# A change to a kernel

A Trainium2 kernel in Tile for eight cores. Each change is traced through the code before it is run; then its result is given, and at the end why.

## The inputs

From the reference program:

~~~python
kernel_name = 'mk_flamingo_gated_d1_seqx_r2_8c6eb8'
~~~

The reference program's inputs, by name, type and shape, before any split over the cores:

~~~text
x: bfloat16 [8, 512, 512]
ctx_1024: bfloat16 [8, 77, 512]
g_xattn: bfloat16 [1]
g_ffn: bfloat16 [1]
L0_xattn_Wk: bfloat16 [512, 512]
L0_xattn_Wv: bfloat16 [512, 512]
L0_xattn_bv: bfloat16 [512]
L0_xattn_Wq: bfloat16 [512, 512]
L0_xattn_bq: bfloat16 [512]
L0_xattn_Wo: bfloat16 [512, 512]
L0_xattn_bo: bfloat16 [512]
L0_ffn_w_gate: bfloat16 [1408, 512]
L0_ffn_w_up: bfloat16 [1408, 512]
L0_ffn_w_down: bfloat16 [512, 1408]
~~~

## The kernel

This version passes the check below. Lines that stand in the diff are not repeated here, as marked.

~~~python
# ... lines 1 to 6 stand in the diff
BF = mybir.dt.bfloat16
F32 = mybir.dt.float32
I16 = mybir.dt.int16
ENG = mybir.EngineType
CORES = ("core_a", "core_b", "hbm")
D = 512
I = 1408
T = 77
IR = I // 8
# ... lines 16 to 24 stand in the diff
        "ctx_1024": (CORES, None, None),
        "L0_ffn_w_gate": (CORES, None),
        "L0_ffn_w_up": (CORES, None),
        "L0_ffn_w_down": (CORES, None),
    }
class Plan:
# ... lines 31 to 37 stand in the diff
            deps.append(self.keys[k][0])
        for k in w:
            wr, rd = self.keys.get(k, (None, []))
            deps += ([wr] if wr is not None else []) + rd
        i = len(self.ops)
        for k in w:
            self.keys[k] = (i, [])
# ... lines 45 to 53 stand in the diff
            for d in o["deps"]:
                succ[d].append(i)
        prio = [0.0] * len(ops)
# ... lines 57 to 63 stand in the diff
        pool = {c: [0.0] * n for c, n in self.slots.items()}
        held = {}
        for o in ops:
            for k in o["rel"]:
                held[k] = [None, held.get(k, [None, 0, 0.0])[1] + 1, 0.0]
        done = 0
        order = []
        while done < len(ops):
            best = []
            for i, rt in ready.items():
                o = ops[i]
                est = max(rt, free.get(o["eng"], 0.0))
                if o["acq"]:
                    c = o["acq"][0]
                    if not pool[c]:
                        continue
                    est = max(est, min(pool[c]))
# ... lines 81 to 88 stand in the diff
                c, k = o["acq"]
                pool[c].remove(min(pool[c]))
                held[k][0] = c
            o["fn"]()
            order.append((est, o["eng"], i))
            fin = est + o["dur"]
            free[o["eng"]] = fin
            end[i] = fin + o["lat"]
            for k in o["rel"]:
                h = held[k]
                h[1] -= 1
                h[2] = max(h[2], fin + self.HOP)
                if not h[1]:
                    pool[h[0]].append(h[2])
            for j in succ[i]:
                left[j] -= 1
                if not left[j]:
                    ready[j] = max([ops[j]["at"]] + [end[d] + (0.13 if ops[d]["eng"] == ops[j]["eng"] and ops[j]["eng"] != "PE" else self.HOP if ops[d]["eng"] != ops[j]["eng"] else 0.0) for d in ops[j]["deps"]])
            done += 1
        return order
def kernel(tc, ins, outs):
    nc = tc.nc
    v, a, g, pe, sp = nc.vector, nc.scalar, nc.gpsimd, nc.tensor, nc.sync
    x, ctx, out = ins["x"], ins["ctx_1024"], outs[0]
    Wk, Wv, Wq, Wo = (ins["L0_xattn_W" + k] for k in "kvqo")
    bv, bq, bo = (ins["L0_xattn_b" + k] for k in "vqo")
    wg, wu, wd = (ins["L0_ffn_w_" + k] for k in ("gate", "up", "down"))
    es = ExitStack()
    with es:
        es.enter_context(nc.allow_low_precision("bf16 intermediates"))
        cst = es.enter_context(tc.sbuf_pool(name="cst", bufs=1))
        wk = es.enter_context(tc.sbuf_pool(name="wk", bufs=4))
        psB = es.enter_context(tc.psum_pool(name="psB", bufs=1))
        def st(shape, dt, name):
            return cst.tile(shape, dt, name=name)
        wgu = [st([128, 8, 4, n], BF, f"wgu{j}") for j, n in enumerate(WN)]
        wdT = st([128, 8, 11, 64], BF, "wdT")
        every = [st([128, 8, 512], BF, f"every{t}") for t in range(4)]
        mine = [st([128, 512], BF, f"mine{t}") for t in range(4)]
        gu_s = [st([128, 4, n], BF, f"gu_s{j}") for j, n in enumerate(WN)]
        wd_s = st([128, 11, 64], BF, "wd_s")
        xs = st([128, 4, 512], BF, "xs")
        draw = st([128, 704], BF, "draw")
        dp = st([128, 704], BF, "dp")
        dq = st([128, 768], BF, "dq")
        ident = st([128, 128], BF, "ident")
        ones = st([1, 128], BF, "ones")
        mhalf = st([128, 4], F32, "mhalf")
        gat = st([1, 2], BF, "gat")
        tg = st([128, 2], F32, "tg")
        Vb = st([T, 512], BF, "Vb")
        pT = [st([T, 128], BF, f"pT{t}") for t in range(4)]
        x1 = [st([128, 512], BF, f"x1_{t}") for t in range(4)]
# ... lines 142 to 157 stand in the diff
        bk = st([128, 80], F32, "bk")
        xT = [st([128, 4, 128], BF, f"xT{t}") for t in range(4)]
        wT = [st([128, 4, 512], BF, f"wT{k}") for k in range(2)]
        vT = st([128, 4, 80], BF, "vT")
        var = st([128, 4, 2], F32, "var")
        rstd = st([128, 4], F32, "rstd")
        cc = es.enter_context(
            tc.collective(
                replica_groups=[list(range(8))],
                shared_outs=[w[:] for w in wgu] + [wdT[:]] + [e[:] for e in every],
                sems=8,
            )
        )
# ... lines 171 to 176 stand in the diff
        es.callback(sx.close)
        psC = []
        P = Plan({"tr": 2, "trA": 2, "sm": 2, "mm": 1, "dn": 1, "g": 1, "u": 1, "hb": 4})
        op = P.op
        tl = {}
        arrive = {}
        clock = [1.05]
        def load(eng, key, dst, src, kb_):
            eng.dma_start(out=dst, in_=src)
            clock[0] += kb_ / 335.0
# ... lines 187 to 208 stand in the diff
        v.memset(warm[:], 0.0)
        hot = psB.tile([128, 512], F32, name="dn")
        for _ in range(30):
# ... lines 212 to 223 stand in the diff
            use_a = cls == "trA"
# ... lines 225 to 231 stand in the diff
            for (eng, dur, fn), dk in zip(evacs, dst_keys):
                j = op(eng, dur, (lambda fn=fn: fn(tl[key])), r=key, w=dk, rel=key, t=t, after=last)
                last = [j]
                if use_a:
                    a_ops.append(j)
        psA_turn, a_ops = [], []
        copy = {"ACT": a.copy, "DVE": v.tensor_copy}
        def tr_block(src, src_key, dst, dst_key, eng, cls=None, t=0, pe_dur=0.43):
            def emit_pe(tp):
# ... lines 241 to 270 stand in the diff
            am, sc, inv = st([128, NB], F32, k + "am"), st([128, NB], BF, k + "sc"), st([128, NB], BF, k + "inv")
            op("DVE", 0.6 if NB == 32 else 0.8, lambda: amax16(am[:], raw.rearrange("p (b e) -> p b e", e=16)), r=raw_key, w=k + "am")
# ... lines 273 to 290 stand in the diff
            tr_block(wks[:, t, :], "wks", kT[:, :, t * 128:(t + 1) * 128], f"kT{t}", "ACT")
        def tr_ctx(tp):
            for c in range(4):
                pe.transpose(tp[:, c, 0:T], cs[:, c * 128:(c + 1) * 128], ident[0:T, 0:T])
        transposed(["cs"], T, tr_ctx, ["cT"], [("DVE", 0.23, lambda tp: v.tensor_copy(cT[:, :, 0:T], tp[:, :, 0:T]))], 0.3)
        small("kp", ["cT", "kT0", "kT1", "kT2", "kT3"], lambda p: mm4(p, kT, cT), 1.0, [("DVE", 0.39, lambda p: v.tensor_copy(kb[:, :, 0:T], p[:, :, 0:T]), [], ["kb"])])
        def tr_bias(tp):
            pe.transpose(tp[:, 0, 0:8], brow[:], ident[0:8, 0:8])
# ... lines 299 to 329 stand in the diff
            mx, sm = st([128, n], F32, k + "mx"), st([128, n], F32, k + "sum")
            b = min(t0, 1)
            def sc_mm(p):
                for t in range(n):
                    for c in range(4):
# ... lines 335 to 341 stand in the diff
                op("ACT", 0.34, lambda t=t: a.activation(pb[:, t, 0:T], s[:, t, 0:T], AF.Exp, scale=SCALE, bias=mx[:, t:t + 1], accum_out=sm[:, t:t + 1]), r=k + "mx", w=f"{k}e{t}", t=b)
            op("DVE", 0.08, lambda: v.reciprocal(sm[:], sm[:]), r=[f"{k}e{t}" for t in range(n)], w=k + "rs", t=b)
            for t in range(n):
# ... lines 345 to 372 stand in the diff
            for j in range(5):
                pe.transpose(flat(tp)[:, j, :], dq[0:64, j * 128:(j + 1) * 128], ident[0:64, 0:64])
        def d_hi(tp):
            for k in range(5):
                pe.transpose(flat(tp)[:, k, :], dq[64:128, 64 + k * 128:192 + k * 128], ident[64:128, 64:128])
            pe.transpose(flat(tp)[:, 5:7, :], dq[:, 640:768], ident[:])
        def d_out(dst, src, r):
# ... lines 380 to 386 stand in the diff
            ("ACT", 0.2, d_out(wd_s[64:128, 5, :], lambda f: f[64:128, 6, :], slice(64, 128))),
        ], 0.3, cls="tr")
        op("POOL", 0.3, lambda: bcast(wdT[:].rearrange("p r j n -> p r (j n)"), wd_s[:].rearrange("p j n -> p (j n)"), 3, wdT[:]), r=[f"ds{i}" for i in range(4)], w="dx")
        op("DMA", 4.0, lambda: None, r="dx", w="wdT", lat=1.2)
        def x_tile(t):
            k = f"x{t}"
            m = lambda: tl[k]
            s6, mv, rb = st([128, 6], F32, k + "st"), st([128, 2], F32, k + "mv"), st([128, 1], F32, k + "rb")
            xc, mg, xq = (st([128, 512], BF, k + n) for n in ("xc", "mg", "xq"))
            am, inf = st([128, 32], F32, k + "am"), st([128, 32], F32, k + "inf")
            sc, inv = st([128, 32], BF, k + "sc"), st([128, 32], BF, k + "inv")
# ... lines 398 to 404 stand in the diff
            op("ACT", 0.57, lambda: a.activation(xc[:].rearrange("p (e b) -> p b e", e=16), m()[:].rearrange("p (b e) -> p b e", e=16), AF.Identity, scale=-1.0, bias=mv[:, 0:1]), r=[k + "m", k + "mv"], w=k + "b", t=t, rel=k)
            op("ACT", 0.48, lambda: a.copy(x1[t][:], m()[:]), r=k + "m", w=k + "x1", t=t, rel=k, after=[P.keys[k + "b"][0]])
            op("POOL", 0.15, lambda: g.tensor_scalar(rb[:], mv[:, 1:2], 36.0, 36.0 * EPS, op0=ALU.mult, op1=ALU.add), r=k + "mv", w=k + "rv", t=t)
            op("POOL", 0.51, lambda: g.tensor_tensor(rb[:], rb[:], mhalf[:, 0:1], op=ALU.pow), r=k + "rv", w=k + "rb", t=t)
            op("DVE", 0.6, lambda: amax16(am[:], xc[:].rearrange("p (e b) -> p b e", e=16)), r=k + "b", w=k + "am", t=t)
# ... lines 410 to 416 stand in the diff
        def open_c():
            sx.close()
# ... lines 419 to 425 stand in the diff
            need = (["wgu0", "wgu1"], ["wgu1", "wgu2"])
            def gu(w_, nm):
                def fn():
                    p = tl[k + nm] = psC[0].tile([128, 2, 512], F32, name=nm)
                    for bk_ in range(2):
                        r = hh * 4 + bk_ * 2
                        dst = p[:, bk_, 0:2 * IR].rearrange("p (r i) -> p r i", r=2)
                        for c in range(4):
                            for kk, (j, o, n, col) in enumerate(PARTS[w_]):
# ... lines 435 to 441 stand in the diff
            def silu():
                for nm in ("s", "y"):
                    tl[k + "_" + nm] = wk.tile([128, 704], BF, name=nm)
                tl[k + "_am"] = wk.tile([128, 44], F32, name="ham")
                tl[k + "_sc"] = wk.tile([128, 44], BF, name="hsc")
                tl[k + "_inv"] = wk.tile([128, 44], BF, name="hinv")
                a.activation(pos(b("s")), nat(tl[k + "g"]), AF.Silu)
            op("ACT", 0.64, silu, r=[k + "g", "silu"], w=k + "b", rel=k + "g", acq=("hb", k + "hb"), t=t)
            op("ACT", 0.64, lambda: a.copy(pos(b("y")), nat(tl[k + "u"])), r=[k + "u", k + "b"], w=k + "m", rel=k + "u", t=t)
            op("DVE", 0.43, lambda: v.tensor_tensor(b("s"), b("s"), b("y"), op=ALU.mult), r=[k + "b", k + "m"], w=k + "b", t=t)
            op("DVE", 0.77, lambda: amax16(b("am"), b("s").rearrange("p (e b) -> p b e", e=16)), r=k + "b", w=k + "am", t=t)
            pk = k + "am"
            op("DVE", 0.08, lambda: v.tensor_scalar(b("sc"), b("am"), 1.0 / 6.0, 1e-12, op0=ALU.mult, op1=ALU.max), r=pk, w=k + "sc", t=t)
            op("DVE", 0.34, lambda: v.reciprocal(b("inv"), b("sc")), r=k + "sc", w=k + "inv", t=t)
            def hq():
# ... lines 457 to 463 stand in the diff
                        pe.transpose(tp[:, j - j0, :], tl["hq", t][:, j * 128:(j + 1) * 128], ident[:])
                def ev(tp, j0=j0, j1=j1):
# ... lines 466 to 472 stand in the diff
                tl[k] = psB.tile([128, 512], F32, name="dn")
                pe.matmul(tl[k][:], ident[:], x1[t][:], start=True, stop=False)
            def chunks(j0, j1):
                def fn():
# ... lines 477 to 492 stand in the diff
~~~

## The check

Each version is built for the chip and then run in the instruction-level simulator with its race detector on. The run must end, and the outputs must be finite and agree with the reference within bounds. A version can fail by a data race, a semaphore race, a deadlock, NaN or inf, wrong values, a read of memory that it has not written, or a refusal by the build. The simulator fills memory that was never written with NaN and refuses most reads of bytes that still belong to an earlier tile. Tile gives a tile its slot at its first write; tiles of one tag take their slots in the order in which the code first writes them, while other ready work may be reordered; a deadlock over slots is found when the kernel is built. The race detector takes semaphore waits and drains, with what follows from them, as order. Queue order serves between TensorE's matmuls and transposes, except in the row-tile case below; on another engine it does not order a compute instruction's write after an earlier compute instruction's read, whatever the distance. It also counts as data races, when nothing orders them, two engines on one PSUM bank and 32-partition quadrant, reads included; two matmuls from different row tiles of one tiling mode into one bank and quadrant; and two Pool instructions in which different Q7 cores both read or both write the same 16 partitions, the cores being counted from each operand's start partition. A wait on an engine's compute instruction covers its earlier compute instructions. Most reads of SBUF or PSUM bytes last written under another tensor's name are refused, padding included.

## Change 1, to the kernel above

~~~diff
--- before.py
+++ after.py
@@ -1,6 +1,7 @@
 from contextlib import ExitStack
 from concourse import mybir
 from concourse.masks import make_identity
+from concourse.replica_groups import CoreAddress, get_dma_mask_from_physical, logical_to_physical_core_id
 AF = mybir.ActivationFunctionType
 ALU = mybir.AluOpType
 AX = mybir.AxisListType
@@ -16,9 +17,11 @@
 EPS = 1e-5
 SCALE = float(D) ** -0.5
 WN = (128, 128, 96)
-WENG = (("POOL", "POOL"),) * 3
-XENG = (("DVE", "DVE"), ("DVE", "DVE"), ("POOL", "POOL"), ("POOL", "POOL"))
-HENG = (("DVE", "POOL"), ("DVE", "POOL"), ("DVE", "POOL"), ("DVE", "DVE"))
+DENG = "PPPP"
+XENG = ("VVVV", "VVPP", "VVPP", "VVPP")
+DUE_GU = (0.0, 5.8, 15.2, 24.6)
+DUE_DN = (11.6, 21.0, 30.4, 34.0)
+HENG = ("VVPP", "VVPP", "VVPP", "VVVV")
 def input_shard_spec():
     return {
         "x": (CORES, None, None),
@@ -31,7 +34,7 @@
     HOP = 0.2
     def __init__(self, slots):
         self.ops, self.keys, self.slots = [], {}, slots
-    def op(self, eng, dur, fn, r=(), w=(), acq=None, rel=(), t=0, lat=0.0, after=(), at=0.0):
+    def op(self, eng, dur, fn, r=(), w=(), acq=None, rel=(), t=0, lat=0.0, after=(), at=0.0, due=None):
         r, w, rel = (tuple([k] if isinstance(k, str) else k) for k in (r, w, rel))
         deps = list(after)
         for k in r:
@@ -45,9 +48,9 @@
         for k in r:
             if k not in w:
                 self.keys[k][1].append(i)
-        self.ops.append(dict(eng=eng, dur=dur, fn=fn, deps=set(deps), acq=acq, rel=rel, t=t, lat=lat, at=at))
+        self.ops.append(dict(eng=eng, dur=dur, fn=fn, deps=set(deps), acq=acq, rel=rel, t=t, lat=lat, at=at, due=due))
         return i
-    def emit(self, bias):
+    def emit(self):
         ops = self.ops
         succ = [[] for _ in ops]
         for i, o in enumerate(ops):
@@ -57,7 +60,9 @@
         for i in reversed(range(len(ops))):
             o = ops[i]
             prio[i] = o["dur"] + o["lat"] + max((prio[j] + (0.13 if ops[j]["eng"] == o["eng"] else self.HOP) for j in succ[i]), default=0.0)
-        rank = [p - bias * o["t"] for p, o in zip(prio, ops)]
+            if o["due"] is not None:
+                prio[i] = 100.0 - o["due"]
+        rank = prio
         left = [len(o["deps"]) for o in ops]
         ready = {i: ops[i]["at"] for i in range(len(ops)) if not left[i]}
         free, end = {}, {}
@@ -81,8 +86,13 @@
                 best.append((est, i))
             assert best, "no instruction can be placed"
             e0, i0 = min(best, key=lambda b: (b[0], -rank[b[1]]))
-            i = max((b for b in best if b[0] <= e0 + 0.2 and ops[b[1]]["eng"] == ops[i0]["eng"]), key=lambda b: rank[b[1]])[1]
-            est = dict((b[1], b[0]) for b in best)[i]
+            same = [b for b in best if ops[b[1]]["eng"] == ops[i0]["eng"]]
+            est, i = max((b for b in same if b[0] <= e0 + 0.05), key=lambda b: rank[b[1]])
+            soon = [b for b in same if b[0] < est + ops[i]["dur"] and rank[b[1]] > rank[i] + 1.0]
+            if soon:
+                eh, ih = max(soon, key=lambda b: rank[b[1]])
+                fit = [b for b in same if b[0] + ops[b[1]]["dur"] <= eh + 0.1]
+                est, i = max(fit, key=lambda b: rank[b[1]]) if fit else (eh, ih)
             o = ops[i]
             del ready[i]
             if o["acq"]:
@@ -142,16 +152,13 @@
         xqT = [st([128, 4, 128], BF, f"xqT{t}") for t in range(4)]
         bor = st([1, 512], BF, "bor")
         brow = st([8, 128], BF, "brow")
-        wraw = [st([128, 512], BF, f"wraw{j}") for j in range(3)]
-        wp = [st([128, 512], BF, f"wp{j}") for j in range(3)]
+        wraw = st([128, 3, 512], BF, "wraw")
+        wp = st([128, 3, 512], BF, "wp")
         wks, wqs, wvs, wos = (st([128, 4, 512], BF, n) for n in ("wks", "wqs", "wvs", "wos"))
         cs = st([T, 512], BF, "cs")
-        cavg = st([128, 128], BF, "cavg")
         kT = st([128, 4, 512], BF, "kT")
         cT = st([128, 4, 80], BF, "cT")
         kb = st([128, 4, 80], BF, "kb")
-        Mf = st([128, 4, 80], F32, "Mf")
-        Mb = st([128, 4, 80], BF, "Mb")
         Mc = st([128, 4, 80], BF, "Mc")
         bcol = st([128, 8], BF, "bcol")
         bvf = st([128, 4], F32, "bvf")
@@ -171,6 +178,17 @@
         def bcast(dst, src, sem, acq):
             inc = cc.remote_dma_broadcast_einops(dst, src, remote_sem=cc.sems[sem], repeat="R p f -> S p R f")
             cc.wait_inc(cc.sems[sem], inc, acquire=[acq])
+        def to_rank0(dst, src, sem):
+            for arm in tc.SwitchCoreId([ENG.Pool], n=512):
+                r = arm.logical % 8
+                first = logical_to_physical_core_id(arm.logical - r, arm.node_id_4)
+                mask = lambda phys: get_dma_mask_from_physical(phys, first)
+                if r:
+                    peer = CoreAddress.from_physical(first)
+                    cc.remote_dma(dst[:, r, :], src, remote_sem=cc.sems[sem], pid=peer.pnc, routing_id=peer.rid, dma_engine_mask=mask(arm.pa.phys))
+                else:
+                    senders = [logical_to_physical_core_id(arm.logical + i, arm.node_id_4) for i in range(1, 8)]
+                    cc.wait_inc(cc.sems[sem], sum(bin(mask(p)).count("1") for p in senders), acquire=[dst])
         es.enter_context(tc.manual_schedule(engines={ENG.PE, ENG.Activation, ENG.DVE, ENG.Pool, ENG.SP}))
         sx = ExitStack()
         psA = sx.enter_context(tc.psum_pool(name="psA", bufs=1))
@@ -187,22 +205,22 @@
             op("LD", 0.0, lambda: None, w=key, at=clock[0] + 0.95)
         rows = lambda w: w[:, :].rearrange("(c p) d -> p c d", p=128)
         xrow = x[0, :, :].rearrange("(t p) d -> p t d", p=128)
-        load(sp, "wraw0", wraw[0][:], wg[0:128, :], 131)
+        load(sp, "wraw0", wraw[:, 0, :], wg[0:128, :], 131)
+        load(sp, "wraw1", wraw[0:48, 1, :], wg[128:176, :], 49)
+        load(sp, "wraw1", wraw[48:128, 1, :], wu[0:80, :], 82)
+        load(sp, "wraw2", wraw[0:96, 2, :], wu[80:176, :], 98)
         load(a, "cs", cs[:], ctx[0, :, :], 79)
         load(sp, "wks", wks[:], rows(Wk), 524)
         load(a, "brow", brow[0:4, :], bq[:].rearrange("(c p) -> c p", p=128), 5)
         load(a, "brow", brow[4:8, :], bv[:].rearrange("(c p) -> c p", p=128), 5)
         load(sp, "wqs", wqs[:], rows(Wq), 524)
-        load(sp, "wraw1", wraw[1][0:48, :], wg[128:176, :], 49)
-        load(sp, "wraw1", wraw[1][48:128, :], wu[0:80, :], 82)
-        load(sp, "xs0", xs[:, 0, :], xrow[:, 0, :], 131)
+        load(sp, "xs0", xs[:, 0:2, :], xrow[:, 0:2, :], 262)
         load(sp, "wvs", wvs[:], rows(Wv), 524)
-        load(sp, "wraw2", wraw[2][0:96, :], wu[80:176, :], 98)
         load(sp, "gat", gat[:, 0:1], ins["g_xattn"][:].unsqueeze(0), 2)
         load(sp, "gat", gat[:, 1:2], ins["g_ffn"][:].unsqueeze(0), 2)
         load(sp, "bor", bor[:], bo[:].unsqueeze(0), 2)
         load(sp, "wos", wos[:], rows(Wo), 524)
-        load(sp, "xs1", xs[:, 1:4, :], xrow[:, 1:4, :], 393)
+        load(sp, "xs1", xs[:, 2:4, :], xrow[:, 2:4, :], 262)
         load(sp, "draw", draw[0:64, :], wd[:, 0:704], 90)
         load(sp, "draw", draw[64:128, :], wd[:, 704:1408], 90)
         warm = st([128, 128], BF, "warm")
@@ -212,12 +230,11 @@
             pe.matmul(hot[:, 0:128], warm[:], warm[:], start=True, stop=True)
         a.activation(warm[0:1, 0:1], warm[0:1, 0:1], AF.Tanh)
         make_identity(nc, ident[:])
-        g.memset(wraw[2][96:128, :], 0.0)
+        g.memset(wraw[96:128, 2, :], 0.0)
         g.memset(ones[:], 1.0)
         g.memset(mhalf[:], -0.5)
-        g.memset(cavg[:], -1.0 / D)
         op("LD", 0.0, lambda: None, w="const", at=2.3)
-        def transposed(src_key, n, emit_pe, dst_keys, evacs, pe_dur, cls=None, t=0):
+        def transposed(src_key, n, emit_pe, dst_keys, evacs, pe_dur, cls=None, t=0, due=None):
             key = "ps:" + dst_keys[0]
             cls = cls or ("trA" if len(psA_turn) % 2 else "tr")
             psA_turn.append(0)
@@ -225,7 +242,7 @@
             def fill():
                 tl[key] = psA.tile([128, 4, 128], BF, name="trA", bufs=2) if use_a else psB.tile([128, 4, 128], BF, name="tr", bufs=2)
                 emit_pe(tl[key])
-            i = op("PE", pe_dur, fill, r=["const", *src_key], w=key, acq=(cls, key), t=t)
+            i = op("PE", pe_dur, fill, r=["const", *src_key], w=key, acq=(cls, key), due=due)
             if use_a:
                 a_ops.append(i)
             last = []
@@ -241,30 +258,36 @@
                 for c in range(4):
                     pe.transpose(tp[:, c, :], src[:, c * 128:(c + 1) * 128], ident[:])
             transposed([src_key], 128, emit_pe, [dst_key], [(eng, 0.48 if eng == "ACT" else 0.33, lambda tp: copy[eng](dst, tp[:]))], pe_dur, cls, t)
-        def small(key, r, emit_pe, dur, evacs):
+        def small(key, r, emit_pe, dur, evacs, cls="sm"):
             pk = "ps:" + key
             def fill():
-                tl[pk] = psA.tile([128, 4, 80], F32, name="sm", bufs=2)
+                if cls == "sm":
+                    tl[pk] = psA.tile([128, 4, 80], F32, name="sm", bufs=2)
+                else:
+                    tl[pk] = psB.tile([128, 512], F32, name="dn")[:, 0:320].rearrange("p (t s) -> p t s", t=4)
                 emit_pe(tl[pk])
-            a_ops.append(op("PE", dur, fill, r=r, w=pk, acq=("sm", pk)))
+            ids = [op("PE", dur, fill, r=r, w=pk, acq=(cls, pk))]
             for eng, d, fn, rr, ww in evacs:
-                a_ops.append(op(eng, d, (lambda fn=fn: fn(tl[pk])), r=[pk, *rr], w=ww, rel=pk))
+                ids.append(op(eng, d, (lambda fn=fn: fn(tl[pk])), r=[pk, *rr], w=ww, rel=pk))
+            if cls == "sm":
+                a_ops.extend(ids)
         def mm4(dst, lhsT, rhs):
             for i in range(4):
                 for c in range(4):
                     pe.matmul(dst[:, i, 0:T], lhsT[:, c, i * 128:(i + 1) * 128], rhs[:, c, 0:T], start=(c == 0), stop=(c == 3))
-        def rounding(k, buf, mg, dst, inv, sc, NB, e1, e2, r_first, dst_key, t=0, rel=()):
+        def rounding(k, buf, mg, dst, inv, sc, NB, engs, r_first, dst_key, t=0, rel=(), after=()):
             N = 16 * NB
             dv, ds, dg = {512: (0.34, 0.20, 1.1), 704: (0.43, 0.25, 1.47)}[N]
             vb = lambda ap: ap.rearrange("p (e b) -> p e b", e=16)
             bc = lambda ap: ap.unsqueeze(1).to_broadcast([128, 16, NB])
             E = {"DVE": (v, dv), "POOL": (g, dg)}
-            op("DVE", dv, lambda: v.tensor_tensor(vb(buf()), vb(buf()), bc(inv()), op=ALU.mult), r=r_first, w=k + "b", t=t)
-            op("DVE", ds, lambda: v.tensor_scalar(mg().bitcast(I16), buf().bitcast(I16), 0x7F80, None, op0=ALU.bitwise_and), r=k + "b", w=k + "m", t=t)
-            op("DVE", ds, lambda: v.tensor_scalar(mg(), mg(), 1.0, 96.0, op0=ALU.max, op1=ALU.mult), r=k + "m", w=k + "m", t=t)
-            op("DVE", dv, lambda: v.tensor_tensor(buf(), buf(), mg(), op=ALU.add), r=[k + "m", k + "b"], w=k + "b", t=t)
-            op(e1, E[e1][1], lambda: E[e1][0].tensor_tensor(buf(), buf(), mg(), op=ALU.subtract), r=[k + "m", k + "b"], w=k + "b", t=t)
-            op(e2, E[e2][1], lambda: E[e2][0].tensor_tensor(vb(dst()), vb(buf()), bc(sc()), op=ALU.mult), r=[k + "b", *r_first], w=dst_key, t=t, rel=rel)
+            e0, e1, e2, e3 = ({"V": "DVE", "P": "POOL"}[c] for c in engs)
+            op(e0, E[e0][1], lambda: E[e0][0].tensor_tensor(vb(buf()), vb(buf()), bc(inv()), op=ALU.mult), r=r_first, w=k + "b", after=after)
+            op("DVE", ds, lambda: v.tensor_scalar(mg().bitcast(I16), buf().bitcast(I16), 0x7F80, None, op0=ALU.bitwise_and), r=k + "b", w=k + "m")
+            op("DVE", ds, lambda: v.tensor_scalar(mg(), mg(), 1.0, 96.0, op0=ALU.max, op1=ALU.mult), r=k + "m", w=k + "m")
+            op(e1, E[e1][1], lambda: E[e1][0].tensor_tensor(buf(), buf(), mg(), op=ALU.add), r=[k + "m", k + "b"], w=k + "b")
+            op(e2, E[e2][1], lambda: E[e2][0].tensor_tensor(buf(), buf(), mg(), op=ALU.subtract), r=[k + "m", k + "b"], w=k + "b")
+            op(e3, E[e3][1], lambda: E[e3][0].tensor_tensor(vb(dst()), vb(buf()), bc(sc()), op=ALU.mult), r=[k + "b", *r_first], w=dst_key, rel=rel)
         def amax16(dst, src):
             v.tensor_reduce(dst, src, axis=AX.X, op=ALU.max, apply_absolute_value=True)
         def weight_scales(k, raw, raw_key, NB):
@@ -273,18 +296,30 @@
             op("DVE", 0.09, lambda: v.tensor_scalar(sc[:], am[:], 1.0 / 6.0, 1e-12, op0=ALU.mult, op1=ALU.max), r=k + "am", w=k + "sc")
             op("DVE", 0.3, lambda: v.reciprocal(inv[:], sc[:]), r=k + "sc", w=k + "inv")
             return sc, inv
+        wam, wsc, winv = st([128, 3, 32], F32, "wam"), st([128, 3, 32], BF, "wsc"), st([128, 3, 32], BF, "winv")
+        wmg = st([128, 3, 512], BF, "wmg")
+        wv4 = wp[:].rearrange("p j (e b) -> p j e b", e=16)
+        wbc = lambda ap: ap.unsqueeze(2).to_broadcast([128, 3, 16, 32])
+        for j in range(3):
+            op("ACT", 0.52, lambda j=j: a.copy(wp[:, j, :].rearrange("p (e b) -> p b e", e=16), wraw[:, j, :].rearrange("p (b e) -> p b e", e=16)), r=["const", f"wraw{j}"], w=f"wp{j}")
+        wps = [f"wp{j}" for j in range(3)]
+        op("DVE", 1.66, lambda: amax16(wam[:], wraw[:].rearrange("p j (b e) -> p j b e", e=16)), r=["const"] + [f"wraw{j}" for j in range(3)], w="wam")
+        op("DVE", 0.12, lambda: v.tensor_scalar(wsc[:], wam[:], 1.0 / 6.0, 1e-12, op0=ALU.mult, op1=ALU.max), r="wam", w="wsc")
+        op("DVE", 0.66, lambda: v.reciprocal(winv[:], wsc[:]), r="wsc", w="winv")
+        op("DVE", 0.86, lambda: v.tensor_tensor(wv4, wv4, wbc(winv[:]), op=ALU.mult), r=["winv", *wps], w="wb")
+        op("DVE", 0.46, lambda: v.tensor_scalar(wmg[:].bitcast(I16), wp[:].bitcast(I16), 0x7F80, None, op0=ALU.bitwise_and), r="wb", w="wm")
+        op("DVE", 0.46, lambda: v.tensor_scalar(wmg[:], wmg[:], 1.0, 96.0, op0=ALU.max, op1=ALU.mult), r="wm", w="wm")
+        op("DVE", 0.86, lambda: v.tensor_tensor(wp[:], wp[:], wmg[:], op=ALU.add), r=["wm", "wb"], w="wb")
+        op("DVE", 0.86, lambda: v.tensor_tensor(wp[:], wp[:], wmg[:], op=ALU.subtract), r=["wm", "wb"], w="wb")
         for j in range(3):
             def piece(j, n):
                 k = f"w{j}"
-                mg = st([128, 512], BF, k + "mg")
-                op("ACT", 0.52, lambda: a.copy(wp[j][:].rearrange("p (e b) -> p b e", e=16), wraw[j][:].rearrange("p (b e) -> p b e", e=16)), r=["const", f"wraw{j}"], w=k + "b")
-                sc, inv = weight_scales(k, wraw[j][:], f"wraw{j}", 32)
-                rounding(k, lambda: wp[j][:], lambda: mg[:], lambda: wp[j][:], lambda: inv[:], lambda: sc[:], 32, *WENG[j], [k + "inv", k + "b"], k + "q")
+                op("DVE", 0.34, lambda: v.tensor_tensor(wv4[:, j], wv4[:, j], wsc[:, j, :].unsqueeze(1).to_broadcast([128, 16, 32]), op=ALU.mult), r=["wb", "wsc"], w=k + "q")
                 def emit_pe(tp):
                     for c in range(4):
-                        pe.transpose(tp[:, c, 0:n], wp[j][0:n, c * 128:(c + 1) * 128], ident[0:n, 0:n])
+                        pe.transpose(tp[:, c, 0:n], wp[0:n, j, c * 128:(c + 1) * 128], ident[0:n, 0:n])
                 transposed([k + "q"], n, emit_pe, [k + "s"], [("ACT", 0.48, lambda tp: a.copy(gu_s[j][:], tp[:, :, 0:n]))], 0.3)
-                i = op("POOL", 0.3, lambda: bcast(wgu[j][:].rearrange("p r c i -> p r (c i)"), gu_s[j][:].rearrange("p c i -> p (c i)"), j, wgu[j][:]), r=k + "s", w=k + "x")
+                op("POOL", 0.3, lambda: bcast(wgu[j][:].rearrange("p r c i -> p r (c i)"), gu_s[j][:].rearrange("p c i -> p (c i)"), j, wgu[j][:]), r=k + "s", w=k + "x")
                 op("DMA", 2.9, lambda: None, r=k + "x", w=f"wgu{j}", lat=1.2 + 2.9 * (2 - j), at=11.5)
             piece(j, WN[j])
         for t in range(4):
@@ -299,31 +334,41 @@
         transposed(["brow"], 8, tr_bias, ["bcol"], [("DVE", 0.07, lambda tp: v.tensor_copy(bcol[:], tp[:, 0, 0:8]))], 0.1)
         op("DVE", 0.07, lambda: v.tensor_copy(bvf[:], bcol[:, 4:8]), r="bcol", w="bvf")
         small("tg", ["const", "gat"], lambda p: pe.matmul(p[:, 0, 0:2], ones[:], gat[:], start=True, stop=True), 0.1, [("ACT", 0.1, lambda p: a.activation(tg[:], p[:, 0, 0:2], AF.Tanh), [], ["tg"])])
-        small("mp", ["wqs", "kb"], lambda p: mm4(p, wqs, kb), 0.7, [
-            ("DVE", 0.39, lambda p: v.tensor_copy(Mb[:, :, 0:T], p[:, :, 0:T]), [], ["Mb"]),
-            ("DVE", 0.39, lambda p: v.tensor_copy(Mf[:, :, 0:T], p[:, :, 0:T]), [], ["Mf"]),
-        ])
+        wqf, wqn = st([128, 4], F32, "wqf"), st([128, 4], BF, "wqn")
+        junk = st([128, 512], BF, "junk")
+        for t in range(4):
+            op("ACT", 0.66, lambda t=t: a.activation(junk[:], wqs[:, t, :], AF.Identity, scale=-1.0 / D, accum_out=wqf[:, t:t + 1]), r="wqs", w=f"wqf{t}")
+        op("DVE", 0.07, lambda: v.tensor_copy(wqn[:], wqf[:]), r=[f"wqf{t}" for t in range(4)], w="wqn")
+        def mc_mm(p):
+            for i in range(4):
+                for c in range(4):
+                    pe.matmul(p[:, i, 0:T], wqs[:, c, i * 128:(i + 1) * 128], kb[:, c, 0:T], start=(c == 0), stop=False)
+                for c in range(4):
+                    pe.matmul(p[:, i, 0:T], wqn[:, c:c + 1].to_broadcast([128, 128]), kb[:, c, 0:T], start=False, stop=(c == 3))
+        small("mp", ["wqs", "kb", "wqn"], mc_mm, 1.3, [("DVE", 0.39, lambda p: v.tensor_copy(Mc[:, :, 0:T], p[:, :, 0:T]), [], ["Mc"])])
         def bk_mm(p):
             for c in range(4):
                 pe.matmul(p[:, 0, 0:T], bcol[:, c:c + 1].to_broadcast([128, 128]), kb[:, c, 0:T], start=(c == 0), stop=(c == 3))
-        def cm_mm(p):
-            for c in range(4):
-                pe.matmul(p[:, 0, 0:T], cavg[:], Mb[:, c, 0:T], start=(c == 0), stop=(c == 3))
         small("bkp", ["bcol", "kb"], bk_mm, 0.3, [("DVE", 0.14, lambda p: v.tensor_copy(bk[:, 0:T], p[:, 0, 0:T]), [], ["bk"])])
-        small("cm", ["const", "Mb"], cm_mm, 0.3, [("DVE", 0.39, lambda p: v.tensor_tensor(Mc[:, :, 0:T], Mf[:, :, 0:T], p[:, 0:1, 0:T].to_broadcast([128, 4, T]), op=ALU.add), ["Mf"], ["Mc"])])
         for t in range(4):
-            tr_block(xs[:, t, :], f"xs{min(t, 1)}", xT[t][:], f"xT{t}", "ACT", t=min(t, 1))
+            tr_block(xs[:, t, :], f"xs{t // 2}", xT[t][:], f"xT{t}", "ACT", cls="tr" if t > 1 else None)
+        rs_ = lambda t0: (lambda: g.tensor_tensor(rstd[:, t0:t0 + 2], rstd[:, t0:t0 + 2], mhalf[:, 0:2], op=ALU.pow))
+        for t in range(2):
             def stat(t):
                 s6 = st([128, 6], F32, f"bn{t}")
-                op("DVE", 0.6, lambda: v.bn_stats(s6[:], xs[:, t, :]), r=f"xs{min(t, 1)}", w=f"bn{t}", t=min(t, 1))
-                op("DVE", 0.07, lambda: v.bn_aggr(var[:, t, :], s6[:]), r=f"bn{t}", w=f"var{t}", t=min(t, 1))
+                op("DVE", 0.6, lambda: v.bn_stats(s6[:], xs[:, t, :]), r="xs0", w=f"bn{t}")
+                op("DVE", 0.07, lambda: v.bn_aggr(var[:, t, :], s6[:]), r=f"bn{t}", w=f"var{t}")
             stat(t)
-        def rs(t0, n):
-            ks = [f"var{t}" for t in range(t0, t0 + n)]
-            op("POOL", 0.18, lambda: g.tensor_scalar(rstd[:, t0:t0 + n], var[:, t0:t0 + n, 1], EPS, None, op0=ALU.add), r=ks, w=f"ve{t0}", t=min(t0, 1))
-            op("POOL", 0.3 + 0.2 * n, lambda: g.tensor_tensor(rstd[:, t0:t0 + n], rstd[:, t0:t0 + n], mhalf[:, 0:n], op=ALU.pow), r=["const", f"ve{t0}"], w=f"rstd{t0}", t=min(t0, 1))
-        rs(0, 1)
-        rs(1, 3)
+        op("POOL", 0.18, lambda: g.tensor_scalar(rstd[:, 0:2], var[:, 0:2, 1], EPS, None, op0=ALU.add), r=["var0", "var1"], w="ve0")
+        op("POOL", 0.7, rs_(0), r=["const", "ve0"], w="rstd0")
+        mean, msq = st([128, 2], F32, "mean"), st([128, 2], F32, "msq")
+        for t in range(2):
+            op("ACT", 0.66, lambda t=t: a.activation(junk[:], xs[:, 2 + t, :], AF.Identity, scale=1.0 / D, accum_out=mean[:, t:t + 1]), r="xs1", w=f"mean{t}")
+            op("ACT", 0.66, lambda t=t: a.activation(junk[:], xs[:, 2 + t, :], AF.Square, scale=D ** -0.5, accum_out=msq[:, t:t + 1]), r="xs1", w=f"msq{t}")
+        op("POOL", 0.18, lambda: g.tensor_tensor(rstd[:, 2:4], mean[:], mean[:], op=ALU.mult), r=["mean0", "mean1"], w="ve2")
+        op("POOL", 0.18, lambda: g.tensor_scalar(rstd[:, 2:4], rstd[:, 2:4], -1.0, EPS, op0=ALU.mult, op1=ALU.add), r="ve2", w="ve2")
+        op("POOL", 0.18, lambda: g.tensor_tensor(rstd[:, 2:4], rstd[:, 2:4], msq[:], op=ALU.add), r=["ve2", "msq0", "msq1"], w="ve2")
+        op("POOL", 0.7, rs_(2), r=["const", "ve2"], w="rstd2")
         def softmax(t0, n):
             k = f"sm{t0}"
             s, pb = st([128, n, 80], F32, k + "s"), st([128, n, 80], BF, k + "pb")
@@ -335,7 +380,7 @@
                         pe.matmul(p[:, t, 0:T], xT[t0 + t][:, c, :], Mc[:, c, 0:T], start=(c == 0), stop=(c == 3))
             def aff(t):
                 return lambda p: v.scalar_tensor_tensor(s[:, t, 0:T], p[:, t, 0:T], rstd[:, t0 + t:t0 + t + 1], bk[:, 0:T], op0=ALU.mult, op1=ALU.add)
-            small(k, ["Mc"] + [f"xT{t0 + t}" for t in range(n)], sc_mm, 0.26 * n, [("DVE", 0.21, aff(t), [f"rstd{t0}", "bk"], [f"{k}s{t}"]) for t in range(n)])
+            small(k, ["Mc"] + [f"xT{t0 + t}" for t in range(n)], sc_mm, 0.26 * n, [("DVE", 0.21, aff(t), [f"rstd{t0}", "bk"], [f"{k}s{t}"]) for t in range(n)], cls="dn" if t0 else "sm")
             op("DVE", 0.15 * n, lambda: v.tensor_reduce(mx[:], s[:, :, 0:T], axis=AX.X, op=ALU.max), r=[f"{k}s{t}" for t in range(n)], w=k + "mx", t=b)
             op("DVE", 0.07, lambda: v.tensor_scalar(mx[:], mx[:], -SCALE, None, op0=ALU.mult), r=k + "mx", w=k + "mx", t=b)
             for t in range(n):
@@ -345,28 +390,28 @@
                 op("DVE", 0.15, lambda t=t: v.tensor_scalar(pb[:, t, 0:T], pb[:, t, 0:T], sm[:, t:t + 1], None, op0=ALU.mult), r=k + "rs", w=f"{k}e{t}", t=b)
                 def tr_p(tp, t=t):
                     pe.transpose(tp[0:T, 0, :], pb[:, t, 0:T], ident[:])
-                transposed([f"{k}e{t}"], T, tr_p, [f"pT{t0 + t}"], [("ACT", 0.16, lambda tp, t=t: a.copy(pT[t0 + t][:], tp[0:T, 0, :]))], 0.11, t=b)
-        softmax(0, 1)
-        softmax(1, 3)
+                transposed([f"{k}e{t}"], T, tr_p, [f"pT{t0 + t}"], [("ACT", 0.16, lambda tp, t=t: a.copy(pT[t0 + t][:], tp[0:T, 0, :]))], 0.11, cls="tr" if t0 else None)
+        softmax(0, 2)
+        softmax(2, 2)
         for k, (w, nm) in enumerate(((wvs, "wvs"), (wos, "wos"))):
             for t in range(4):
                 tr_block(w[:, t, :], nm, wT[k][:, :, t * 128:(t + 1) * 128], f"wT{k}{t}", "DVE" if t % 2 else "ACT")
         def vT_mm(p):
             mm4(p, wT[0], cT)
-        small("vp", ["cT"] + [f"wT0{t}" for t in range(4)], vT_mm, 1.0, [
-            ("DVE", 0.2, (lambda p, i=i: v.tensor_scalar(vT[:, i, 0:T], p[:, i, 0:T], bvf[:, i:i + 1], None, op0=ALU.add)), ["bvf"], [f"vT{i}"]) for i in range(4)
+        small("vp", ["cT"] + [f"wT0{t}" for t in range(4)], vT_mm, 0.7, [
+            ("DVE", 0.39, lambda p: v.tensor_tensor(vT[:, :, 0:T], p[:, :, 0:T], bvf[:].unsqueeze(2).to_broadcast([128, 4, T]), op=ALU.add), ["bvf"], ["vT"])
         ])
         def vb_mm():
             mm = tl["vb"] = psB.tile([128, 512], F32, name="dn")
             for c in range(4):
                 pe.matmul(mm[0:T, :], vT[:, c, 0:T], wT[1][:, c, :], start=(c == 0), stop=False)
             pe.matmul(mm[0:T, :], ones[:, 0:T], bor[:], start=False, stop=True)
-        op("PE", 1.6, vb_mm, r=["bor", "const"] + [f"vT{i}" for i in range(4)] + [f"wT1{t}" for t in range(4)], w="vb", acq=("dn", "vb"))
+        op("PE", 1.6, vb_mm, r=["bor", "const"] + ["vT"] + [f"wT1{t}" for t in range(4)], w="vb", acq=("dn", "vb"))
         op("ACT", 0.57, lambda: a.activation(Vb[:], tl["vb"][0:T, :], AF.Identity, scale=tg[0:T, 0:1]), r=["vb", "tg"], w="Vb", rel="vb")
         dmg = st([128, 704], BF, "dmg")
         dsc, dinv = weight_scales("d", draw[:], "draw", 44)
         op("ACT", 0.68, lambda: a.copy(dp[:].rearrange("p (e b) -> p b e", e=16), draw[:].rearrange("p (b e) -> p b e", e=16)), r="draw", w="db")
-        rounding("d", lambda: dp[:], lambda: dmg[:], lambda: dq[:, 0:704], lambda: dinv[:], lambda: dsc[:], 44, "POOL", "POOL", ["dinv", "db"], "dq")
+        rounding("d", lambda: dp[:], lambda: dmg[:], lambda: dq[:, 0:704], lambda: dinv[:], lambda: dsc[:], 44, DENG, ["dinv", "db"], "dq")
         op("POOL", 0.2, lambda: g.tensor_copy(dq[:, 704:768], dq[:, 0:64]), r="dq", w="dq2")
         flat = lambda tp: tp[:].rearrange("p j (h n) -> p (j h) n", h=2)
         def d_lo(tp):
@@ -380,7 +425,7 @@
             return lambda tp: a.activation(dst, src(flat(tp)), AF.Identity, scale=tg[r, 1:2])
         full = slice(0, 128)
         op("LD", 0, lambda: None, r=["dq", "dq2", "tg"], w="dqq")
-        transposed(["dqq"], 128, d_lo, ["ds0"], [("ACT", 0.41, d_out(wd_s[:, 0:5, :], lambda f: f[:, 0:5, :], full))], 0.14)
+        transposed(["dqq"], 128, d_lo, ["ds0"], [("ACT", 0.41, d_out(wd_s[:, 0:5, :], lambda f: f[:, 0:5, :], full))], 0.14, cls="tr")
         transposed(["dqq"], 128, d_hi, ["ds1", "ds2", "ds3"], [
             ("ACT", 0.41, d_out(wd_s[:, 6:11, :], lambda f: f[:, 0:5, :], full)),
             ("ACT", 0.2, d_out(wd_s[0:64, 5, :], lambda f: f[0:64, 5, :], slice(0, 64))),
@@ -398,7 +443,7 @@
             def res():
                 tl[k] = psB.tile([128, 512], F32, name="mm")
                 pe.matmul(m()[:], ident[:], xs[:, t, :], start=True, stop=False)
-            op("PE", 0.3, res, r=[f"xs{min(t, 1)}", "const"], w=k + "m", acq=("mm", k), t=t, after=[P.keys[f"x{t - 1}x1"][0]] if t else ())
+            op("PE", 0.3, res, r=[f"xs{t // 2}", "const"], w=k + "m", acq=("mm", k), t=t, after=[P.keys[f"x{t - 1}x1"][0]] if t else ())
             op("PE", 0.3, lambda: pe.matmul(m()[:], pT[t][:], Vb[:], start=False, stop=True), r=[f"pT{t}", "Vb"], w=k + "m", t=t)
             op("DVE", 0.6, lambda: v.bn_stats(s6[:], m()[:]), r=k + "m", w=k + "st", t=t, rel=k)
             op("DVE", 0.07, lambda: v.bn_aggr(mv[:], s6[:]), r=k + "st", w=k + "mv", t=t)
@@ -410,7 +455,7 @@
             op("DVE", 0.15, lambda: v.tensor_scalar(sc[:], am[:], rb[:], 1e-12, op0=ALU.mult, op1=ALU.max), r=[k + "am", k + "rb"], w=k + "sc", t=t)
             op("DVE", 0.27, lambda: v.reciprocal(inf[:], sc[:]), r=k + "sc", w=k + "if", t=t)
             op("DVE", 0.15, lambda: v.tensor_scalar(inv[:], inf[:], rb[:], -6.0, op0=ALU.mult, op1=ALU.mult), r=[k + "if", k + "rb"], w=k + "inv", t=t)
-            rounding(k, lambda: xc[:], lambda: mg[:], lambda: xq[:], lambda: inv[:], lambda: sc[:], 32, *XENG[t], [k + "inv", k + "b"], k + "q", t=t)
+            rounding(k, lambda: xc[:], lambda: mg[:], lambda: xq[:], lambda: inv[:], lambda: sc[:], 32, XENG[t], [k + "inv", k + "b"], k + "q", t=t)
             tr_block(xq[:], k + "q", xqT[t][:], f"xqT{t}", "ACT", cls="tr", t=t)
         for t in range(4):
             x_tile(t)
@@ -419,7 +464,7 @@
             psC.append(es.enter_context(tc.psum_pool(name="psC", bufs=1, reuse_waits="tile")))
         op("NONE", 0.0, open_c, w="psC", after=a_ops)
         spare = st([1, 1], BF, "spare")
-        op("ACT", 1.3, lambda: a.activation(spare[:], warm[0:1, 1:2], AF.Silu), r=[f"sm1e{t}" for t in range(3)], w="silu")
+        op("ACT", 1.3, lambda: a.activation(spare[:], warm[0:1, 1:2], AF.Silu), r=["sm2e0", "sm2e1", "xqT0"], w="silu")
         PARTS = (((0, 0, 128, 0), (1, 0, 48, 128)), ((1, 48, 80, 0), (2, 0, 96, 80)))
         def half(t, hh):
             k = f"h{t}{hh}"
@@ -435,7 +480,7 @@
                                 pe.matmul(dst[:, :, col:col + n], xqT[t][:, c, :], wgu[j][:, r:r + 2, c, o:o + n], start=(c == 0 and kk == 0), stop=(c == 3 and kk == 1))
                 return fn
             for w_, nm in ((0, "g"), (1, "u")):
-                op("PE", 1.45, gu(w_, nm), r=["psC", f"xqT{t}", *need[w_]], w=k + nm, acq=(nm, k + nm), t=t)
+                op("PE", 1.45, gu(w_, nm), r=["psC", f"xqT{t}", *need[w_]], w=k + nm, acq=(nm, k + nm), due=DUE_GU[t] + 2.9 * hh + 1.45 * w_)
             pos = lambda ap: ap.rearrange("p (e k b) -> p k b e", e=16, k=2)
             nat = lambda p: p[:, :, 0:352].rearrange("p k (b e) -> p k b e", e=16)
             b = lambda nm: tl[k + "_" + nm][:]
@@ -457,7 +502,7 @@
                 if ("hq", t) not in tl:
                     tl["hq", t] = wk.tile([128, I], BF, name="hq", bufs=3)
                 return tl["hq", t][:, hh * 704:(hh + 1) * 704]
-            rounding(k, lambda: b("s"), lambda: b("y"), hq, lambda: b("inv"), lambda: b("sc"), 44, *HENG[t], [k + "inv", k + "b"], k + "q", t=t, rel=k + "hb")
+            rounding(k, lambda: b("s"), lambda: b("y"), hq, lambda: b("inv"), lambda: b("sc"), 44, HENG[t], [k + "inv", k + "b"], k + "q", t=t, rel=k + "hb")
             for j0, j1 in ((5, 9), (9, 11)) if hh else ((0, 4), (4, 5)):
                 def tr_h(tp, j0=j0, j1=j1):
                     for j in range(j0, j1):
@@ -466,7 +511,7 @@
                     if ("hT", t) not in tl:
                         tl["hT", t] = wk.tile([128, 11, 128], BF, name="hT", bufs=2)
                     a.copy(tl["hT", t][:, j0:j1, :], tp[:, 0:j1 - j0, :])
-                transposed([f"h{t}{i}q" for i in range(hh + 1)], 128, tr_h, [f"hT{t}{j0}"], [("ACT", 0.06 + 0.105 * (j1 - j0), ev)], 0.07 * (j1 - j0), cls="tr", t=t)
+                transposed([f"h{t}{i}q" for i in range(hh + 1)], 128, tr_h, [f"hT{t}{j0}"], [("ACT", 0.06 + 0.105 * (j1 - j0), ev)], 0.07 * (j1 - j0), cls="tr", due=DUE_DN[t] + j0 * 0.01)
         def down(t):
             k = f"dn{t}"
             def start():
@@ -477,16 +522,20 @@
                     for j in range(j0, j1):
                         pe.matmul(tl[k][:], tl["hT", t][:, j, :], wdT[:, :, j, :], start=False, stop=(j == 10))
                 return fn
-            op("PE", 0.26, start, r=[f"x{t}x1", f"hT{t}0"], w=k, acq=("dn", k), t=t)
-            op("PE", 1.3, chunks(0, 5), r=["wdT", f"hT{t}0", f"hT{t}4"], w=k, t=t)
-            op("PE", 1.57, chunks(5, 11), r=["wdT", f"hT{t}5", f"hT{t}9"], w=k, t=t)
+            op("PE", 0.26, start, r=[f"x{t}x1", f"hT{t}0"], w=k, acq=("dn", k), due=DUE_DN[t] + 0.5)
+            op("PE", 1.3, chunks(0, 5), r=["wdT", f"hT{t}0", f"hT{t}4"], w=k, due=DUE_DN[t] + 0.7)
+            op("PE", 1.57, chunks(5, 11), r=["wdT", f"hT{t}5", f"hT{t}9"], w=k, due=DUE_DN[t] + 2.0)
             op("ACT", 0.48, lambda: a.copy(mine[t][:], tl[k][:]), r=k, w=f"mine{t}", rel=k, t=t)
-            op("POOL", 0.3, lambda: bcast(every[t][:], mine[t][:], 4 + t, every[t][:]), r=f"mine{t}", w=f"ox{t}", t=t)
-            op("DMA", 2.9, lambda: None, r=f"ox{t}", w=f"every{t}", lat=1.2, t=t)
-            op("SP", 0.4, lambda: sp.dma_start(out=out[:, t * 128:(t + 1) * 128, :].rearrange("r p f -> p r f"), in_=every[t][:]), r=f"every{t}", w=f"st{t}", t=t)
+            op("POOL", 0.3, lambda: to_rank0(every[t][:], mine[t][:], 4 + t), r=f"mine{t}", w=f"ox{t}", t=t)
+            op("DMA", 0.5, lambda: None, r=f"ox{t}", w=f"every{t}", lat=1.2, t=t)
+            def store():
+                rows_ = slice(t * 128, (t + 1) * 128)
+                sp.dma_start(out=out[0, rows_, :], in_=mine[t][:])
+                sp.dma_start(out=out[1:8, rows_, :].rearrange("r p f -> p r f"), in_=every[t][:, 1:8, :])
+            op("SP", 0.4, store, r=f"every{t}", w=f"st{t}", t=t)
             op("DMA", 3.2, lambda: None, r=f"st{t}", w=f"out{t}", t=t)
         for t in range(4):
             half(t, 0)
             half(t, 1)
             down(t)
-        P.emit(6.0)
+        P.emit()
~~~

### Trace

1. Hunks in the diff's order.
- Imports: three core-address helpers.
- Constants: four-letter engine strings and due times replace pairs. WENG goes.
- Plan: `due` replaces the bias, and the pick rule may favour an instruction that is soon ready.
- Tiles: `wraw` and `wp` become single `[128, 3, 512]` tiles. `cavg`, `Mf` and `Mb` go.
- `to_rank0`: a per-core switch on Pool, using semaphores 4 to 7.
- Loads: reordered, and `xs` is split 2+2.
- `small` may use psB tag "dn", and `rounding` takes four engines.
- Weights: three pieces are rounded together with `wam`, `wsc`, `winv` and `wmg`.
- Score matrix: centred by `wqn` in PSUM.
- Statistics for tiles 2 and 3: on ACT, with `junk`, `mean` and `msq`.
- Softmax: split (0,2) and (2,2). `vT` is evacuated in one instruction.
- Output: sent to rank 0, then `store` on SP.

2. Loads and weights. Does every byte of `wraw` have a writer before `amax16(wam[:], wraw[:]...)`? Slice 0 gets 128 rows, slice 1 gets 0:48 and 48:128, and slice 2 gets 0:96 by DMA and 96:128 by `g.memset(wraw[96:128, 2, :], 0.0)`. The instruction lists all three keys and "const". `wp` is filled by three ACT copies, all named in `wps`. `winv[:].unsqueeze(2).to_broadcast([128, 3, 16, 32])` has three free dims, the same count as the `wv4` view. The mask, clamp, add and subtract cover 1536 elements per partition. The last multiply runs on each j, reading "wb" and "wsc". The chain is complete.

3. Centring. The old code added -1/D times the sum over all 512 output rows of M. The new value is `wqn`, -1/D times the row sums of Wq, contracted with `kb`. Chunk c of `wqs` holds rows c·128+p, and `wqn[:, c:c + 1]` holds the same rows, so the algebra agrees. For i=0 there are eight matmuls: start on the first, stop on the eighth. For i=3 it is the same on columns 240 to 316 of one bank. A later start clears bits only under finished groups, so by the Trainium skill's PSUM page no data is lost. The broadcast stationary operand has the form `bk_mm` uses, with in-bounds steps of 0. `wqn` is rounded to bf16, but so was `Mb`; the error is relative to the mean alone.

4. Statistics. Tiles 2 and 3 take mean = Σ x/D and msq = Σ (x·D^-0.5)² = Σ x²/D, both accumulated into F32. Pool then forms -mean²+EPS+msq and raises it to -0.5. Each "ve2" step names the previous one as its read, and the last names both msq keys. `softmax(2, 2)` reads "rstd2", whose slice 2:4 has just been written. `junk` is rewritten by eight ACT instructions and never read; Tile orders those writes.

5. PSUM. psA holds trA 2 + sm 2 = 4 banks, psB holds tr 2 + mm 1 + dn 1 = 4, and psC takes psA's four. Could the second softmax still sit in psA when `sx.close()` runs? It uses "dn", its pT transposes use "tr", and xT2 and xT3 use "tr"; the rest of the psA users are in `a_ops`. For slot "dn", `sm2` and `vb` each release after their evacuation, and `dn0` needs `hT00`, which needs "silu", which needs "sm2e0" and "sm2e1". So `dn0` cannot hold the slot ahead of `sm2`. No cycle closes.

6. Scheduler. `fit` and `soon` draw only from `best`, which already leaves out instructions without a slot. hT has two slots that the Plan does not model. Can hT2 be written before the dn0 chunks are placed? wgu is modelled as ready near 21.4 us (11.5+2.9+1.2+5.8). hT2 then needs eight earlier 1.45 us projections, its own two and a rounding, so about 40 us. The loads total near 3255 KB, so `draw` lands near 11.7 us. About 8 us of rounding, the transposes and 5.2 us of DMA put wdT in the high twenties. The dn0 chunks, with the earlier due times, come first on that estimate.

7. Engines. "P" puts SBUF-only tensor_tensor work on Pool: `buf`, `mg`, `inv`, `sc`. None is in PSUM, and all start at partition 0. The `vT` add has one PSUM input and one SBUF input, which is legal for VectorE.

8. Output transfer. The old `bcast` wrote all eight slots of `every[t]` on every core. Now, for r=1, `cc.remote_dma(dst[:, r, :], src, ...)` addresses `CoreAddress.from_physical(first)`, so rank 0's slot 1 is written; r=7 writes rank 0's slot 7. Rank 0 waits for the sum of the seven senders' mask popcounts on semaphore 4+t. Each t has its own semaphore, and the wait acquires `dst`. On rank 0 the store of slots 1 to 7 therefore follows landed data, and slot 0 comes from local `mine[t]`. Rank 0 closes.

9. What do ranks 1 to 7 read? `store` stands outside the switch, so every core issues `sp.dma_start(out=out[1:8, rows_, :]..., in_=every[t][:, 1:8, :])`. On rank 3 no peer addresses its `every[t]`, since all seven senders go to `first`. No memset or local write of `every` is printed. The old broadcast was its only source of data, and its wait went with it. So rank 3 reads 7·512 bf16 per partition of never-written SBUF: NaN in the simulator, copied into its `out[1:8]`. Its `out[0]` gets its own batch, which would be correct on rank 0 alone. The same holds for t=0 to 3.

10. Does a line make those outputs irrelevant? `input_shard_spec` covers inputs; no printed line says which core's `out` is compared. The name `to_rank0` and the use of `mine[t]` as row 0 on every core suggest that only rank 0's copy is meant to count. That is an intention, not a line that closes the read. Even then seven cores move NaN bytes on every schedule.

11. Weighing. The arithmetic, slots and engines close in steps 2 to 7, and rank 0's path closes in step 8. The standing fault is step 9: certain on every schedule, and first met at the t=0 store on ranks 1 to 7. NaN enters their outputs through a plain DMA, ahead of any numeric comparison of the misplaced `out[0]`. The forecast is failure by NaN, with real doubt because the comparison may look at rank 0 alone.

Verdict before the run: it produces NaN or inf (chance of passing: 45 in 100).

### Result

The version read memory that it had not written, or went out of bounds.

~~~text
concourse.bass_interp.WorkerFailure: Worker process crashed during simulation: 5 (exit code 1), 7 (exit code 1), 8 (exit code 1)
Worker 5 raised RuntimeError: Attempt to read data for sbuf tensor every0_107 (id: 10) accessed memory that's uninitialized
(The other workers' errors are in this exception's `raised`, and on stderr.)
~~~

## Trying a fix

Step 9 found this fault. Worker 5's `every0_107` is the t=0 tile `every0`, read by `store` through `every[t][:, 1:8, :]` on a core to which `to_rank0` sends nothing. That read needs a guard naming rank 0; memsetting `every` instead would race the peers' writes there.

~~~diff
--- before.py
+++ after.py
@@ -532,5 +532,7 @@
                 rows_ = slice(t * 128, (t + 1) * 128)
                 sp.dma_start(out=out[0, rows_, :], in_=mine[t][:])
-                sp.dma_start(out=out[1:8, rows_, :].rearrange("r p f -> p r f"), in_=every[t][:, 1:8, :])
+                for arm in tc.SwitchCoreId([ENG.SP], n=512):
+                    if arm.logical % 8 == 0:
+                        sp.dma_start(out=out[1:8, rows_, :].rearrange("r p f -> p r f"), in_=every[t][:, 1:8, :])
             op("SP", 0.4, store, r=f"every{t}", w=f"st{t}", t=t)
             op("DMA", 3.2, lambda: None, r=f"st{t}", w=f"out{t}", t=t)
~~~

Only rank 0 now reads slots 1 to 7, after the Pool switch has joined and the largest announced count has arrived. The same guard serves all four t. New risks are four switches on SP and their empty arms. A second fault may follow: ranks 1 to 7 leave `out[1:8]` unwritten and hold their own batch in `out[0]`, which fails if every rank's output is compared. That doubt weighs most. Chance of passing: 60 in 100.

The patched version passed the check.

The run confirms that the guarded read passes for all four t (not run on a chip). The patch cures the fault: ranks 1 to 7 no longer issue the read. They give up `out[1:8]`, which the check accepts. The forecast second fault did not appear, and the printed code shows no other place to mend. "would race the peers' writes" goes too far: a memset ordered before the peers' sends does not race.

## Why change 1 failed

The deciding rule comes from the check: most reads of memory that the version has not written are refused, a plain DMA's read of SBUF among them, whether or not the result is used. In the earlier kernel the broadcast into all eight slots on every core, with its acquire, protected this read. Afterwards the wait is declared in rank 0's arm alone; on the other ranks the join only pads the count, so waiting there lands no data. On a chip the unguarded DMA would likely move stale bytes into ignored rows, with rank 0's result intact (not run).

The trace in hindsight. The cause was found, but the forecast named the wrong form of failure: NaN, where the message shows a refused read. Step 9 decided it.

False words:
- Step 9, "NaN in the simulator, copied into its `out[1:8]`": the read is refused and nothing is copied.
- Step 10, "seven cores move NaN bytes": none does; the read is refused first.
- Step 11, "NaN enters their outputs through a plain DMA": the run stops at the read.

Step 6 rests on estimated times. The doubt in step 10 is settled by the patched version's pass: ranks 1 to 7 may leave those rows unwritten. The trace named no second fault, and the pass shows none.

To carry over. When a broadcast to all cores becomes a send to one core, check every read of the destination buffer that all cores still execute. On the cores that no longer receive, that read finds unwritten memory unless something else has written the buffer, and the check then refuses most such reads, a plain DMA's from SBUF among them, even if the result is never used.
